# Reordering of TensorE work in the steady turn (split accumulation groups), and a late placement of the K product and residual add in the last B turn

A Trainium2 kernel in raw Bass, reviewed for correctness before it was run.

## The reference

~~~python
import numpy as np
import jax
import jax.numpy as jnp
def _softmax(x, axis=-1):
    return jax.nn.softmax(x, axis=axis)
def _gelu(x):
    return jax.nn.gelu(x, approximate=True)
def _silu(x):
    return jax.nn.silu(x)
def _sigmoid(x):
    return jax.nn.sigmoid(x)
def _layernorm(x, axis=-1, eps=1e-05):
    m = jnp.mean(x, axis=axis, keepdims=True)
    v = jnp.var(x, axis=axis, keepdims=True)
    return (x - m) / jnp.sqrt(v + eps)
def _scatter_add(tgt, idx, src, axis=0):
    return tgt.at[idx].add(src)
def _segment_sum(src, seg, n):
    return jax.ops.segment_sum(src, seg, n)
kernel_name = 'mk_adj_preln_d2_adj_r2_3ed6f8'
def setup_inputs(seed: int=0):
    np.random.seed(seed)
    _w = jnp.asarray
    def _rec_inputs():
        import jax
        import jax.numpy as jnp
        _gk = jax.random.key(seed)
        x = -0.0003929 + 0.9999 * jax.random.normal(jax.random.fold_in(_gk, 1), (32, 256, 512), jnp.float32)
        _a = jax.random.bernoulli(jax.random.fold_in(_gk, 2), 0.0078125, (256, 256))
        _a = jnp.logical_or(_a, jnp.swapaxes(_a, -1, -2))
        _a = jnp.logical_or(_a, jnp.eye(256, dtype=bool))
        _af = _a.astype(jnp.float32)
        _af = _af * jax.random.uniform(jax.random.fold_in(_gk, 3), (256, 256), jnp.float32, 0.05, 0.198159)
        adj = _af
        return (x, adj)
    x, adj = _rec_inputs()
    def _L0_gnn_setup():
        import jax, jax.numpy as jnp
        import numpy as np
        NEG_SLOPE = 0.01
        key = jax.random.key(seed)
        k1, k2, k3, k4, k5 = jax.random.split(key, 5)
        B, C, N, O = (32, 256, 512, 256)
        x = jax.random.normal(k1, (B, C, N), dtype=jnp.float32)
        wq = jax.random.normal(k2, (C,), dtype=jnp.float32) * (1.0 / np.sqrt(C))
        wk = jax.random.normal(k3, (C,), dtype=jnp.float32) * (1.0 / np.sqrt(C))
        wm = jax.random.normal(k4, (O, C), dtype=jnp.float32) * (1.0 / np.sqrt(C))
        bm = jax.random.normal(k5, (O,), dtype=jnp.float32) * 0.01
        return {'x': x, 'wq': wq, 'wk': wk, 'wm': wm, 'bm': bm}
    _L0_gnn_all = _L0_gnn_setup()
    _L0_gnn_in = {k: v for k, v in _L0_gnn_all.items() if k in ('wq', 'wk', 'bm')}
    del _L0_gnn_all
    def _L1_gnn_setup():
        import jax, jax.numpy as jnp
        import numpy as np
        EPS = 1e-08
        def _row_stochastic_causal(A, causal_mask):
            A = A * causal_mask
            deg = jnp.maximum(A.sum(axis=-1, keepdims=True), EPS)
            return A / deg
        key = jax.random.key(seed)
        k = jax.random.split(key, 5)
        B, N, D = (4, 1024, 512)
        s = 1.0 / np.sqrt(D)
        h = jax.random.normal(k[0], (B, N, D), dtype=jnp.float32)
        W_lang = jax.random.normal(k[1], (D, D), dtype=jnp.float32) * s
        W_grav = jax.random.normal(k[2], (D, D), dtype=jnp.float32) * s
        W_V = jax.random.normal(k[3], (D, D), dtype=jnp.float32) * s
        W_O = jax.random.normal(k[4], (D, D), dtype=jnp.float32) * s
        causal_mask = jnp.tril(jnp.ones((N, N), dtype=jnp.float32))
        gate_logit = jnp.zeros((), jnp.float32)
        log_sigma = jnp.zeros((), jnp.float32)
        return {'h': h, 'causal_mask': causal_mask, 'W_lang': W_lang, 'W_grav': W_grav, 'W_V': W_V, 'W_O': W_O, 'gate_logit': gate_logit, 'log_sigma': log_sigma}
    _L1_gnn_all = _L1_gnn_setup()
    _L1_gnn_in = {k: v for k, v in _L1_gnn_all.items() if k in ('W_lang', 'W_grav', 'W_V', 'W_O', 'gate_logit', 'log_sigma')}
    del _L1_gnn_all
    return {'x': x, 'adj': adj, 'L0_gnn_wq': _L0_gnn_in['wq'], 'L0_gnn_wk': _L0_gnn_in['wk'], 'L0_gnn_bm': _L0_gnn_in['bm'], 'L1_gnn_W_lang': _L1_gnn_in['W_lang'], 'L1_gnn_W_grav': _L1_gnn_in['W_grav'], 'L1_gnn_W_V': _L1_gnn_in['W_V'], 'L1_gnn_W_O': _L1_gnn_in['W_O'], 'L1_gnn_gate_logit': _L1_gnn_in['gate_logit'], 'L1_gnn_log_sigma': _L1_gnn_in['log_sigma']}
def reference(x, adj, L0_gnn_wq, L0_gnn_wk, L0_gnn_bm, L1_gnn_W_lang, L1_gnn_W_grav, L1_gnn_W_V, L1_gnn_W_O, L1_gnn_gate_logit, L1_gnn_log_sigma):
    import jax
    import jax.numpy as jnp
    def _L0_gnn_ref(x, wq, wk, wm, bm):
        import jax, jax.numpy as jnp
        import numpy as np
        NEG_SLOPE = 0.01
        q = jnp.einsum('c,bcn->bn', wq, x)
        k = jnp.einsum('c,bcn->bn', wk, x)
        scores = q[:, None, :] + k[:, :, None]
        scores = jnp.where(scores > 0, scores, NEG_SLOPE * scores)
        att = jax.nn.softmax(scores, axis=-1)
        agg = jnp.einsum('bcn,bmn->bcm', x, att)
        out = jnp.einsum('oc,bcm->bom', wm, agg) + bm[None, :, None]
        return jax.nn.relu(out)
    def _L1_gnn_ref(h, causal_mask, W_lang, W_grav, W_V, W_O, gate_logit, log_sigma):
        import jax, jax.numpy as jnp
        import numpy as np
        EPS = 1e-08
        def _row_stochastic_causal(A, causal_mask):
            A = A * causal_mask
            deg = jnp.maximum(A.sum(axis=-1, keepdims=True), EPS)
            return A / deg
        z_l = jnp.einsum('bnd,ed->bne', h, W_lang)
        z_g = jnp.einsum('bnd,ed->bne', h, W_grav)
        v = jnp.einsum('bnd,ed->bne', h, W_V)
        N = h.shape[-2]
        not_eye = 1.0 - jnp.eye(N, dtype=h.dtype)
        zn = z_l / jnp.maximum(jnp.linalg.norm(z_l, axis=-1, keepdims=True), EPS)
        A_l = jnp.maximum(jnp.einsum('bnd,bmd->bnm', zn, zn), 0.0) * not_eye
        sq = jnp.sum(z_g * z_g, axis=-1, keepdims=True)
        d2 = jnp.maximum(sq + jnp.swapaxes(sq, -1, -2) - 2.0 * jnp.einsum('bnd,bmd->bnm', z_g, z_g), 0.0)
        sigma = jnp.exp(log_sigma)
        A_g = jnp.exp(-d2 / (2.0 * sigma * sigma)) * not_eye
        K_l = _row_stochastic_causal(A_l, causal_mask)
        K_g = _row_stochastic_causal(A_g, causal_mask)
        w_l = jax.nn.sigmoid(gate_logit)
        K = w_l * K_l + (1.0 - w_l) * K_g
        out = jnp.einsum('bnm,bmd->bnd', K, v)
        return jnp.einsum('bnd,ed->bne', out, W_O)
    h = jnp.maximum(_layernorm(x, axis=-1), 0.0)
    x = x + _L0_gnn_ref(h, L0_gnn_wq, L0_gnn_wk, adj, L0_gnn_bm)
    h = jnp.maximum(_layernorm(x, axis=-1), 0.0)
    x = x + _L1_gnn_ref(h, adj, L1_gnn_W_lang, L1_gnn_W_grav, L1_gnn_W_V, L1_gnn_W_O, L1_gnn_gate_logit, L1_gnn_log_sigma)
    return x
_drawn_inputs = setup_inputs
def setup_inputs(seed=0):
    import zlib
    import numpy as np
    out = dict(_drawn_inputs(seed))
    spreads = {}
    factors = {'L0_gnn_wq': 8.0, 'L0_gnn_wk': 8.0, 'L0_gnn_bm': 6.229, 'L1_gnn_W_lang': 4.445}
    for name, (base, spread) in spreads.items():
        noise = np.random.default_rng([zlib.crc32(name.encode()), seed]).standard_normal(out[name].shape)
        drawn = base * np.exp(spread * noise) if base else spread * noise
        out[name] = jnp.asarray(drawn.astype(out[name].dtype))
    for name, factor in factors.items():
        out[name] = (out[name] * factor).astype(out[name].dtype)
    return out
~~~

## The kernel before

This version passed the check below.

Parts that the change does not touch are left out, as marked.

~~~python
from contextlib import ExitStack
import concourse.bass as bass
from concourse import mybir
P = 128
F32 = mybir.dt.float32
F32R = mybir.dt.float32r
ALU = mybir.AluOpType
ACT = mybir.ActivationFunctionType
AX_X = mybir.AxisListType.X
RMAX = bass.bass_isa.ReduceOp.max
SLOPE = 0.01
LN_EPS = 1e-5
EPS = 1e-8
def reached(eng, semaphore, count):
    if not (isinstance(count, int) and count <= 0):
        eng.wait_ge(semaphore, count)
def reached_apart(eng, semaphore, count, passed):
    eng.wait_ge(semaphore, count)
    if not isinstance(count, int):
        eng.sem_inc(passed, 1)
def program(nc, x, adj, wq, wk, bm, w_lang, w_grav, w_v, w_o, gate_logit, log_sigma, out):
    B, C, D = x.shape
    CT = C // P
    DT = D // P
    TRI = [max((d + 1) * P, 2 * P) for d in range(DT)]
    FOLD_ORDER = (0, 3, 1, 2)
    assert C == 2 * P and D == 4 * P and B % 2 == 0 and B >= 4
    x_v = x.rearrange("b (t p) d -> b p t d", p=P)
    out_v = out.rearrange("b (t p) d -> b p t d", p=P)
    with ExitStack() as ctx:
        def sb(name, shape, dt=F32):
            return ctx.enter_context(nc.sbuf_tensor(name, shape, dt))
        def sem(name):
            return ctx.enter_context(nc.semaphore(name))
# ... lines 35 to 50 left out
        tri_lo = sb("tri_lo", [P, 2, DT, D], F32R)
        wvo_hi = sb("wvo_hi", [P, DT, D], F32R)
        wvo_lo = sb("wvo_lo", [P, DT, D], F32R)
        xs = sb("xs", [P, 2, CT, D])
        x2 = sb("x2", [P, 2, CT, D])
# ... lines 56 to 87 left out
        rstd2 = sb("rstd2", [P, CT])
        ht_hi = sb("ht_hi", [P, DT, C], F32R)
        ht_lo = sb("ht_lo", [P, DT, C], F32R)
        t_hi = sb("t_hi", [P, 2, DT, C], F32R)
        t_lo = sb("t_lo", [P, 2, DT, C], F32R)
        y_gram = sb("y_gram", [P, 2, 2, CT, C])
        ys, gram = y_gram[:, 0], y_gram[:, 1]
# ... lines 95 to 107 left out
        bank = ctx.enter_context(nc.psum_tensor("bank", [P, 8, 512], F32))
        def as_weight(buffer):
            return buffer.rearrange("p a (t s) c -> p (a t) (s c)", s=2)
        w_slot = [[y_gram[:, part].rearrange("p k t c -> p k (t c)") for part in range(2)],
                  [lang_grav[:, :, :, :].rearrange("p a t c -> p a (t c)"), x2[:, 1]]]
        w_hi = [as_weight(t_hi[:, :, :, :]), wvo_hi]
        w_lo = [as_weight(t_lo[:, :, :, :]), wvo_lo]
        w_o_hi = [ht_hi[:, :, :].rearrange("p (t s) c -> p t (s c)", s=2), u_hi[:, :, :]]
        w_o_lo = [ht_lo[:, :, :].rearrange("p (t s) c -> p t (s c)", s=2), u_lo[:, :, :]]
        def tri_place(k, d):
            return bank[:, ((4, 4, 5, 6), (0, 0, 1, 3))[k][d], TRI[0] * (d == 1):TRI[0] * (d == 1) + TRI[d]]
# ... lines 119 to 164 left out
        r_rows_ready = sem("r_rows_ready")
        r_rows_copied = sem("r_rows_copied")
        att_made = sems("att_made", 2)
        att_hi_made = sems("att_hi_made", 2)
# ... lines 169 to 190 left out
        t_hi_made = [sems(f"t_hi_made_{k}", 2) for k in range(2)]
        t_split = [sems(f"t_split_{k}", 2) for k in range(2)]
        y_ready = sems("y_ready", 2)
        ys_copied = sems("ys_copied", 2)
        yt_ready = sems("yt_ready", 2)
# ... lines 196 to 213 left out
        k_made = sem("k_made")
        u_ready = sems("u_ready", 2)
        u_copied = sems("u_copied", 2)
        u_split = sems("u_split", 2)
        kt_ready = sem("kt_ready")
        kt_hi_made = sem("kt_hi_made")
        kt_split = sem("kt_split")
        agg_ready = sems("agg_ready", 2)
        out_made = sems("out_made", 2)
        def low_part(lo, full, hi, done):
            nc.vector.tensor_tensor(lo, full, hi.bitcast(F32), ALU.subtract).then_inc(done, 1)
        def product(dst, pairs, begins=True, ends=True):
            for n, ((lhs_hi, lhs_lo), (rhs_hi, rhs_lo)) in enumerate(pairs):
                nc.tensor.matmul(dst, lhs_lo, rhs_hi, start=(begins and n == 0), stop=False)
                nc.tensor.matmul(dst, lhs_hi, rhs_lo, start=False, stop=False)
                last = nc.tensor.matmul(dst, lhs_hi, rhs_hi, start=False, stop=(ends and n == len(pairs) - 1))
            return last
        def turns(eng, turn):
# ... lines 232 to 240 left out
        def which(i, half):
            if not isinstance(i, int):
                return True, True, True, True
            return tuple(0 <= i + half + ahead < B for ahead in (-1, 0, 1, 2))
        def opens(i):
            return isinstance(i, int) and i < 0
        def dma_count(i, half, ahead):
            return i * 8 + 16 * ((half + ahead) // 2 + 1)
        block = ctx.enter_context(nc.Block())
        @block.sync
        def _(sp):
# ... lines 252 to 264 left out
            def turn(i, half):
                has_k, has_b, _, has_n = which(i, half)
                if has_b and has_n:
                    for ct in range(CT):
                        sp.wait_ge(x2_made[ct], i + (half + 1))
                    sp.dma_start(xs[:, half], x_v[i + (half + 2)]).then_inc(x_loaded[half], 16)
                if has_k:
                    for ct in range(CT):
                        sp.wait_ge(out_made[ct], i + half)
                    sp.dma_start(out_v[i + (half - 1)], x2[:, 1 - half]).then_inc(stored[1 - half], 16)
            turns(sp, turn)
# ... lines 276 to 278 left out
        def _(pool):
# ... lines 280 to 309 left out
            def turn(i, half):
                _, has_b, has_a, has_n = which(i, half)
                b_count, a_count, n_count = i + (half + 1), i + (half + 2), i + (half + 3)
                if has_a:
# ... lines 314 to 318 left out
                    pool.wait_ge(r_split, a_count)
                    nc.gpsimd.tensor_tensor(r_diag[:], ident[:, None, :].to_broadcast([P, 2 * DT, P]),
                                            r_parts[:, :, None].bitcast(F32).to_broadcast([P, 2 * DT, P]),
                                            ALU.mult).then_inc(r_diag_made, 1)
                    pool.wait_ge(att_made[0], a_count)
# ... lines 324 to 340 left out
                if has_b:
# ... lines 342 to 353 left out
                    pool.wait_ge(cols_split, b_count)
                    nc.gpsimd.tensor_tensor(diag[:, 4:8, :], ident[:, None, :].to_broadcast([P, 4, P]),
                                            col_parts[:, 4:8, None].bitcast(F32).to_broadcast([P, 4, P]),
                                            ALU.mult).then_inc(row_diag_made[1], 1)
                if has_a:
# ... lines 359 to 371 left out
        def _(act):
# ... lines 373 to 416 left out
            def turn(i, half):
                has_k, has_b, has_a, has_n = which(i, half)
                k_count, b_count, a_count, n_count = i + half, i + (half + 1), i + (half + 2), i + (half + 3)
                def features_high(h):
                    act.wait_ge(ah_ready[h], a_count)
# ... lines 422 to 427 left out
                if has_b:
                    for h in (1, 0):
                        act.wait_ge(ht_ready[h], b_count)
                        nc.scalar.activation(ht_hi[:, 2 * h:2 * h + 2, :],
                                             bank[:, 4 + 3 * h, :].rearrange("p (t c) -> p t c", t=2),
                                             ACT.Relu).then_inc(ht_hi_made[h], 1)
# ... lines 434 to 441 left out
                def t_high(k, h):
                    act.wait_ge(t_ready[k][h], b_count)
                    nc.scalar.activation(t_hi[:, k, 2 * h:2 * h + 2, :],
                                         bank[:, 4 + 2 * k + h, :].rearrange("p (t c) -> p t c", t=2),
                                         ACT.Copy).then_inc(t_hi_made[k][h], 1)
                def copy_y(k):
                    act.wait_ge(y_ready[k], b_count)
                    nc.scalar.activation(ys[:, k], bank[:, 1 + k, :].rearrange("p (t c) -> p t c", t=CT),
                                         ACT.Copy).then_inc(ys_copied[k], 1)
                if has_b:
                    t_high(0, 1)
                if has_k:
                    act.wait_ge(kt_ready, k_count)
                    nc.scalar.activation(kt_hi[:], bank[:, 6, :].rearrange("p (t c) -> p t c", t=CT),
                                         ACT.Copy).then_inc(kt_hi_made, 1)
                if has_b:
                    t_high(0, 0)
                if has_a:
                    act.wait_ge(r_rows_ready, a_count)
                    nc.scalar.activation(r_rows[:], bank[:, 2, :], ACT.Copy).then_inc(r_rows_copied, 1)
                if opens(i):
                    tri_high(0)
# ... lines 464 to 496 left out
                if has_b:
# ... lines 498 to 502 left out
                    for ct in range(CT):
                        act.wait_ge(u_ready[ct], b_count)
                        nc.scalar.activation(u_hi[:, ct, :], bank[:, 1 + ct, :], ACT.Copy)
                        if has_a:
                            act.wait_ge(x2_made[ct], a_count)
                        nc.scalar.activation(msg[:, ct, :], bank[:, 1 + ct, :], ACT.Copy).then_inc(u_copied[ct], 1)
                if opens(i):
                    for n, d in enumerate(FOLD_ORDER):
                        act.wait_ge(wvo_ready, n + 1)
                        nc.scalar.activation(wvo_hi[:, d, :], bank[:, 4 + d, :], ACT.Copy).then_inc(wvo_hi_made, 1)
            turns(act, turn)
        @block.vector
        def _(dve):
# ... lines 516 to 540 left out
            def weight_low(k):
                for part in range(2):
                    rows = slice(2 * part, 2 * part + 2)
                    dve.wait_ge(w_hi_made[k], part + 1)
                    low_part(w_lo[k % 2][:, rows, :], w_slot[k % 2][part], w_hi[k % 2][:, rows, :], w_lo_made[k])
            def tri_low(k):
                dve.wait_ge(tri_hi_made[k], 1)
                for d in range(DT):
                    src = tri_place(k, d)
                    if d:
                        nc.vector.tensor_tensor(tri_lo[:, k, d, 0:d * P], src[:, 0:d * P],
                                                tri_hi[:, k, d, 0:d * P].bitcast(F32), ALU.subtract)
                    own_block = slice(d * P, (d + 1) * P)
                    last = nc.vector.scalar_tensor_tensor(out=tri_lo[:, k, d, own_block], in0=src[:, own_block],
                                                          scalar=0.5, in1=tri_hi[:, k, d, own_block].bitcast(F32),
# ... lines 556 to 558 left out
            dve.wait_ge(exp_made, 2)
            nc.vector.tensor_scalar(gate[:], gate[:], 1.0, None, ALU.add).then_inc(mix_made, 1)
            nc.vector.tensor_scalar(sigma[:], sigma[:], sigma[:, 0:1], -2.0, ALU.mult, ALU.mult).then_inc(mix_made, 1)
            dve.wait_ge(mix_made, 2)
# ... lines 563 to 571 left out
            def turn(i, half):
                has_k, has_b, has_a, has_n = which(i, half)
                k_count, b_count, a_count, n_count = i + half, i + (half + 1), i + (half + 2), i + (half + 3)
                def features_qk(h):
                    dve.wait_ge(ah_ready[1] if h else ah_hi_made[0], a_count)
                    nc.vector.tensor_copy(qk[:, 2 * h:2 * h + 2, :],
                                          bank[:, 2 * h:2 * h + 2, C:C + 2]).then_inc(qk_copied, 1)
                def features_low(h):
                    if h == 1:
                        dve.wait_ge(ah_hi_made[1], a_count)
                    low_part(ah_lo[:, 2 * h:2 * h + 2, :], bank[:, 2 * h:2 * h + 2, 0:C],
                             ah_hi[:, 2 * h:2 * h + 2, :], ah_split[h])
                if has_k:
                    dve.wait_ge(grav_made, k_count)
                    nc.vector.tensor_tensor(deg[:, 0:2], deg[:, 0:2], cols[:, 0:2], ALU.mult).then_inc(deg_scaled, 1)
                    dve.wait_ge(deg_scaled, k_count)
                    nc.vector.tensor_scalar(deg[:], deg[:], EPS, None, ALU.max).then_inc(deg_clamped, 1)
                    dve.wait_ge(deg_clamped, k_count)
                    nc.vector.tensor_tensor(coef[:, 0:2], mix[:, 0:2], cols[:, 0:2], ALU.mult)
                    nc.vector.reciprocal(deg[:], deg[:]).then_inc(deg_inverted, 1)
                def nodes_low(h):
                    dve.wait_ge(ht_hi_made[h], b_count)
                    nc.vector.scalar_tensor_tensor(
                        out=ht_lo[:, 2 * h:2 * h + 2, :],
                        in0=bank[:, 4 + 3 * h, :].rearrange("p (t c) -> p t c", t=2), scalar=0.0,
                        in1=ht_hi[:, 2 * h:2 * h + 2, :].bitcast(F32),
                        op0=ALU.max, op1=ALU.subtract).then_inc(ht_split[h], 1)
                if has_b:
                    nodes_low(1)
                if has_a:
                    features_qk(0)
                if has_k:
                    dve.wait_ge(deg_inverted, k_count)
                    nc.vector.tensor_tensor(deg[:], deg[:], coef[:], ALU.mult).then_inc(deg_mixed, 1)
                if has_b:
                    nodes_low(0)
                if has_a:
                    features_qk(1)
                    dve.wait_ge(qk_copied, a_count * 2)
                    nc.vector.reduce_max(q_part[:], qk[:, :, 0], AX_X).then_inc(q_part_made, 1)
                if has_k:
                    dve.wait_ge(deg_mixed, k_count)
                    for ct in range(CT):
                        last = nc.vector.tensor_scalar(grav[:, ct, :], grav[:, ct, :], deg[:, 2 + ct:3 + ct], None,
                                                       ALU.mult)
                    last.then_inc(grav_scaled, 1)
                if has_a:
                    dve.wait_ge(q_max_made, a_count)
                    nc.vector.tensor_scalar(q_off[:], qk[:, :, 0], q_max[:, 0:1], None, ALU.subtract)
                    nc.vector.tensor_scalar(k_pos[:], qk[:, :, 1], q_max[:, 0:1], 0.0, ALU.add,
                                            ALU.max).then_inc(qk_off_made, 1)
                if has_k:
                    dve.wait_ge(grav_scaled, k_count)
                    for ct in range(CT):
                        last = nc.vector.scalar_tensor_tensor(
                            out=lang[:, ct, :], in0=lang[:, ct, :], scalar=deg[:, ct:ct + 1], in1=grav[:, ct, :],
                            op0=ALU.mult, op1=ALU.add)
                    last.then_inc(k_made, 1)
                if has_a:
                    features_low(0)
                    features_low(1)
                if opens(i):
                    weight_low(1)
                def t_low(k, h):
                    dve.wait_ge(t_hi_made[k][h], b_count)
                    low_part(t_lo[:, k, 2 * h:2 * h + 2, :],
                             bank[:, 4 + 2 * k + h, :].rearrange("p (t c) -> p t c", t=2),
                             t_hi[:, k, 2 * h:2 * h + 2, :], t_split[k][h])
                if has_b:
                    t_low(0, 1)
                if has_k:
                    dve.wait_ge(kt_hi_made, k_count)
                    low_part(kt_lo[:], bank[:, 6, :].rearrange("p (t c) -> p t c", t=CT), kt_hi[:], kt_split)
                if has_b:
                    t_low(0, 0)
                if has_a:
                    dve.wait_ge(r_rows_copied, a_count)
                    for n in range(DT):
                        last = nc.vector.tensor_scalar(att[:, n, :], r_rows[:], att_c[:, n:n + 1], att_a[:, n:n + 1],
                                                       ALU.mult, ALU.max)
                        if n % 2:
                            last.then_inc(att_made[n // 2], 1)
                if opens(i):
                    tri_low(0)
                if has_b:
                    t_low(1, 1)
                if has_k:
                    for ct in range(CT):
                        dve.wait_ge(agg_ready[ct], k_count)
                        nc.vector.tensor_tensor(x2[:, 1 - half, ct, :], bank[:, ct, :], x2[:, 1 - half, ct, :],
                                                ALU.add).then_inc(out_made[ct], 1)
                if has_a:
                    dve.wait_ge(att_hi_made[0], a_count)
                    low_part(att_lo[:, 0:2, :], att[:, 0:2, :], att_hi[:, 0:2, :], att_split[0])
                if has_n:
                    norm_stats(half, dma_count(i, half, 2))
                if has_b:
                    t_low(1, 0)
                if has_n:
                    aggregate(stats1, mv1, stats1_made, mv1_made, n_count)
                if has_a:
                    dve.wait_ge(att_hi_made[1], a_count)
                    low_part(att_lo[:, 2, :], att[:, 2, :], att_hi[:, 2, :], att_split[1])
                    if opens(i):
                        weight_low(2)
                        tri_low(1)
                    dve.wait_ge(sum_ready, a_count)
                    nc.vector.reciprocal(inv_sum[:], bank[:, 7, :]).then_inc(inv_sum_made, 1)
                def scale_messages(ct):
                    dve.wait_ge(msg_ready[ct], a_count)
                    nc.vector.tensor_tensor(msg[:, ct, :], bank[:, 5 + ct, :], inv_sum[:],
                                            ALU.mult).then_inc(msg_scaled[ct], 1)
                if has_b:
                    for k in range(2):
                        dve.wait_ge(yt_ready[k], b_count)
                        nc.vector.tensor_tensor(gram[:, k], bank[:, 3 + k, :].rearrange("p (t c) -> p t c", t=CT),
                                                ys[:, k], ALU.add).then_inc(gram_made[k], 1)
                    for k in range(2):
                        dve.wait_ge(gram_made[k], b_count)
                        for ct in range(CT):
                            last = nc.vector.scalar_tensor_tensor(
                                out=own[:, 2 * k + ct, :], in0=gram[:, k, ct, ct * P:(ct + 1) * P], scalar=1.0, in1=ident[:],
                                op0=ALU.mult, op1=ALU.mult, accum_out=cols[:, 2 * k + ct:2 * k + ct + 1])
                    last.then_inc(sq_made, 1)
                if has_a:
                    dve.wait_ge(inv_sum_made, a_count)
                    scale_messages(0)
                if has_b:
                    dve.wait_ge(cols_hi_made, b_count)
                    nc.vector.tensor_tensor(diag[:, 0:4, :], ident[:, None, :].to_broadcast([P, 4, P]),
                                            col_parts[:, 0:4, None].bitcast(F32).to_broadcast([P, 4, P]),
                                            ALU.mult).then_inc(row_diag_made[0], 1)
                if opens(i):
                    for t in range(DT):
                        dve.wait_ge(wo_hi_made, t + 1)
                        low_part(w_o_lo[t // 2][:, t % 2, :], bank[:, t, :], w_o_hi[t // 2][:, t % 2, :], wo_split)
                if has_a:
                    scale_messages(1)
                if has_b:
                    dve.wait_ge(rows_ready, b_count)
                    rows = bank[:, 0, :].rearrange("p (k c) -> p k c", k=2)
                    nc.vector.tensor_scalar(g_bias[:], cols[:, 2:4], neg_rate[:, 0:1], None, ALU.mult)
                    nc.vector.scalar_tensor_tensor(
                        out=grav[:], in0=gram[:, 1], scalar=-2.0, in1=rows[:, 1:2, :].to_broadcast([P, CT, C]),
                        op0=ALU.mult, op1=ALU.add).then_inc(dist_made, 1)
                if has_a:
                    par = (half + 1) % 2
                    dve.wait_ge(msg_made[1], a_count)
                    reached(dve, stored[par], dma_count(i, half, -1))
                    nc.vector.tensor_tensor(x2[:, par, 1, :], xs[:, par, 1, :], msg[:, 1, :],
                                            ALU.add).then_inc(x2_made[1], 1)
                    statistics(x2[:, par], stats2, stats2_made, lambda ct: dve.wait_ge(x2_made[ct], a_count))
                    aggregate(stats2, mv2, stats2_made, mv2_made, a_count)
                if has_b:
                    nc.vector.scalar_tensor_tensor(
                        out=lang[:], in0=gram[:, 0], scalar=0.0, in1=rows[:, 0:1, :].to_broadcast([P, CT, C]),
                        op0=ALU.max, op1=ALU.mult).then_inc(relu_made, 1)
                if has_a:
                    dve.wait_ge(rstd2_made, a_count)
                    for ct in range(CT):
                        last = nc.vector.tensor_scalar(normed[:, ct, :], x2[:, par, ct, :], mv2[:, ct, 0:1],
                                                       rstd2[:, ct:ct + 1], ALU.subtract, ALU.mult)
                    last.then_inc(normed_made, 1)
                if has_b:
                    dve.wait_ge(relu_made, b_count)
                    for ct in range(CT):
                        last = nc.vector.scalar_tensor_tensor(
# ... lines 739 to 747 left out
                if opens(i):
                    for n, d in enumerate(FOLD_ORDER):
                        dve.wait_ge(wvo_hi_made, n + 1)
                        low_part(wvo_lo[:, d, :], bank[:, 4 + d, :], wvo_hi[:, d, :], wvo_split)
            turns(dve, turn)
        @block.tensor
        def _(pe):
            def turned(dst, src, done=None):
                last = nc.tensor.transpose(dst, src, ident[:])
                if done is not None:
                    last.then_inc(done, 1)
            pe.wait_ge(ident_made, 2)
            pe.wait_ge(consts_made, 2)
            pe.wait_ge(adj_loaded, 16)
            for c in range(CT):
                for o in range(CT):
                    turned(bank[:, 7, (c * CT + o) * P:(c * CT + o + 1) * P], adj_rows[:, o, c * P:(c + 1) * P],
                           adj_turned if c == o == CT - 1 else None)
            pe.wait_ge(adj_lo_made, 2)
            def triangle(k):
# ... lines 768 to 770 left out
                        pe.wait_ge(ah_split[h], 1)
                for d in range(DT):
                    last = product(tri_place(k, d),
                                   [((w_hi[k][:, t, d * P:(d + 1) * P], w_lo[k][:, t, d * P:(d + 1) * P]),
                                     (w_hi[k][:, t, 0:TRI[d]], w_lo[k][:, t, 0:TRI[d]])) for t in range(DT)])
                last.then_inc(tri_ready[k], 1)
            def turn_w_o():
                pe.wait_ge(tri_split[1], 1)
                pe.wait_ge(r_rows_copied, 1)
                pe.wait_ge(w_loaded[3], 32)
                for t in range(DT):
                    for e in range(DT):
                        turned(bank[:, t, e * P:(e + 1) * P], w_slot[1][e // 2][:, e % 2, t * P:(t + 1) * P],
                               wo_turned if e == DT - 1 else None)
            def fold_weights():
                pe.wait_ge(w_lo_made[2], 2)
                pe.wait_ge(wo_split, DT)
                pe.wait_ge(msg_scaled[0], 1)
                for n, d in enumerate(FOLD_ORDER):
                    if n == 2:
                        pe.wait_ge(msg_scaled[1], 1)
                    product(bank[:, 4 + d, :],
                            [((w_hi[0][:, t, d * P:(d + 1) * P], w_lo[0][:, t, d * P:(d + 1) * P]),
                              (w_o_hi[t // 2][:, t % 2, :], w_o_lo[t // 2][:, t % 2, :])) for t in range(DT)]).then_inc(wvo_ready, 1)
            def turn(i, half):
                has_k, has_b, has_a, _ = which(i, half)
                k_count, b_count, a_count = i + half, i + (half + 1), i + (half + 2)
                def features(h):
                    for n in range(2 * h, 2 * h + 2):
                        nodes = slice(n * P, (n + 1) * P)
                        last = product(bank[:, n, 0:C + 2],
                                       [((h1_hi[:, c, nodes], h1_lo[:, c, nodes]),
                                         (adj_t_hi[:, c, :], adj_t_lo[:, c, :])) for c in range(CT)])
                    last.then_inc(ah_ready[h], 1)
                def tri_product(k, e):
                    h, s = e // 2, e % 2
                    last = product(bank[:, 4 + 2 * k + h, s * C:(s + 1) * C],
                                   [((tri_hi[:, k, d, e * P:(e + 1) * P], tri_lo[:, k, d, e * P:(e + 1) * P]),
                                     (ht_hi[:, d, :], ht_lo[:, d, :])) for d in range(e, DT)])
                    if s == 0:
                        last.then_inc(t_ready[k][h], 1)
                def spread(dst, diagonals):
                    nc.tensor.matmul(dst, ones[:], diagonals[:, 4:8, :].rearrange("p t n -> p (t n)"),
                                     start=True, stop=False)
                    return nc.tensor.matmul(dst, ones[:], diagonals[:, 0:4, :].rearrange("p t n -> p (t n)"),
                                            start=False, stop=True)
                def y_product(k):
                    for t in range(CT):
                        nodes = slice(t * P, (t + 1) * P)
                        last = product(bank[:, 1 + k, t * C:(t + 1) * C],
                                       [((t_hi[:, k, e, nodes], t_lo[:, k, e, nodes]),
                                         (ht_hi[:, e, :], ht_lo[:, e, :])) for e in range(DT)])
                    last.then_inc(y_ready[k], 1)
                def turn_y(k):
                    pe.wait_ge(ys_copied[k], b_count)
                    for t in range(CT):
                        for s in range(CT):
                            turned(bank[:, 3 + k, (t * CT + s) * P:(t * CT + s + 1) * P],
                                   ys[:, k, s, t * P:(t + 1) * P], yt_ready[k] if t == s == CT - 1 else None)
                def messages(ct, first, last):
                    outs = slice(ct * P, (ct + 1) * P)
                    return product(bank[:, 5 + ct, :],
                                   [((ah_hi[:, n, outs], ah_lo[:, n, outs]),
                                     (att_hi[:, n, :], att_lo[:, n, :])) for n in range(first, last)],
                                   begins=first == 0, ends=last == DT)
                def mixed_nodes():
                    for t in range(CT):
                        nodes = slice(t * P, (t + 1) * P)
                        product(bank[:, 1 + t, :],
                                [((ht_hi[:, d, nodes], ht_lo[:, d, nodes]),
                                  (wvo_hi[:, d, :], wvo_lo[:, d, :])) for d in range(DT)]).then_inc(u_ready[t], 1)
                if has_a:
                    pe.wait_ge(h1_split, a_count)
                    if has_k:
                        pe.wait_ge(relu_made, k_count)
                        pe.wait_ge(u_copied[0], k_count)
                    features(0)
                if has_b:
                    pe.wait_ge(normed_made, b_count)
                    if isinstance(i, int) and i + half == 0:
                        pe.wait_ge(wvo_split, DT)
                    for h in (1, 0):
                        for s in range(2):
                            d = 2 * h + s
                            for t in range(CT):
                                turned(bank[:, 4 + 3 * h, (s * CT + t) * P:(s * CT + t + 1) * P],
                                       normed[:, t, d * P:(d + 1) * P], ht_ready[h] if s == t == 1 else None)
                if has_a:
                    if has_k:
                        pe.wait_ge(u_copied[1], k_count)
                    features(1)
                if opens(i):
                    triangle(0)
                if has_b:
                    pe.wait_ge(ht_split[1], b_count)
                    tri_product(0, 3)
                    tri_product(0, 2)
                    pe.wait_ge(ht_split[0], b_count)
                    tri_product(0, 1)
                    tri_product(0, 0)
                if has_k:
                    pe.wait_ge(k_made, k_count)
                    for t in range(CT):
                        for s in range(CT):
                            turned(bank[:, 6, (t * CT + s) * P:(t * CT + s + 1) * P],
                                   lang[:, s, t * P:(t + 1) * P], kt_ready if t == s == CT - 1 else None)
                if has_b:
                    tri_product(1, 3)
                    tri_product(1, 2)
                if has_a:
                    pe.wait_ge(r_diag_made, a_count)
                    pe.wait_ge(ah_split[1], a_count)
                    spread(bank[:, 2, :], r_diag).then_inc(r_rows_ready, 1)
                if opens(i):
                    triangle(1)
                if has_k:
                    pe.wait_ge(kt_split, k_count)
                    pe.wait_ge(u_split[1], k_count)
                    if has_a:
                        pe.wait_ge(ah_split[0], a_count)
                    for t in range(CT):
                        nodes = slice(t * P, (t + 1) * P)
                        product(bank[:, t, :],
                                [((kt_hi[:, m, nodes], kt_lo[:, m, nodes]),
                                  (u_hi[:, m, :], u_lo[:, m, :])) for m in range(CT)]).then_inc(agg_ready[t], 1)
                if has_b:
                    tri_product(1, 1)
                    tri_product(1, 0)
                    for h in range(2):
                        pe.wait_ge(t_split[0][h], b_count)
                    if has_k:
                        pe.wait_ge(out_made[1], k_count)
                    y_product(0)
                    pe.wait_ge(t_split[1][1], b_count)
                if has_a:
                    pe.wait_ge(sum_split, a_count)
                    nc.tensor.matmul(bank[:, 7, :], ones[:], sum_lo[:], start=True, stop=False)
                    nc.tensor.matmul(bank[:, 7, :], ones[:], sum_hi[:], start=False, stop=True).then_inc(sum_ready, 1)
                if has_b:
                    pe.wait_ge(t_split[1][0], b_count)
                    if has_a:
                        pe.wait_ge(r_rows_copied, a_count)
                    y_product(1)
                    turn_y(0)
                if opens(i):
                    pe.wait_ge(tri_split[0], 1)
                if has_a:
                    pe.wait_ge(att_split[0], a_count)
                    messages(0, 0, 1)
                if has_b:
                    turn_y(1)
                if has_a:
                    pe.wait_ge(att_split[1], a_count)
                    pe.wait_ge(att_tail_split, a_count)
                    messages(0, 1, DT).then_inc(msg_ready[0], 1)
                    if opens(i):
                        turn_w_o()
                    messages(1, 0, DT).then_inc(msg_ready[1], 1)
                if has_b:
                    if not has_a:
                        mixed_nodes()
                    for part in range(2):
                        pe.wait_ge(row_diag_made[part], b_count)
                    spread(bank[:, 0, :], diag).then_inc(rows_ready, 1)
                    if has_a:
                        mixed_nodes()
                if opens(i):
                    fold_weights()
            turns(pe, turn)
_INS = ["x", "adj", "L0_gnn_wq", "L0_gnn_wk", "L0_gnn_bm", "L1_gnn_W_lang", "L1_gnn_W_grav", "L1_gnn_W_V",
        "L1_gnn_W_O", "L1_gnn_gate_logit", "L1_gnn_log_sigma"]
def kernel(**inputs):
    import numpy as _np
    import concourse.bacc as _bacc
    from concourse import mybir as _mybir
    from concourse.bass_utils import run_bass_kernel_spmd as _run
    nc = _bacc.Bacc("TRN2", target_bir_lowering=False, num_devices=1)
    arrays, args = {}, []
    for name in _INS:
        a = _np.ascontiguousarray(inputs[name])
        if a.ndim == 0:
            a = a.reshape(1)
        arrays[f"in_{name}"] = a
        args.append(nc.dram_tensor(f"in_{name}", a.shape, _mybir.dt.from_np(a.dtype), kind="ExternalInput").ap())
    shape = inputs["x"].shape
    args.append(nc.dram_tensor("out_x", shape, _mybir.dt.float32, kind="ExternalOutput").ap())
    program(nc, *args)
    r = _run(nc, [arrays], core_ids=[0])
    return r.results[0]["out_x"]
~~~

## The change

The change fills TensorE stalls. The last chunk of `tri_product(0, 0)` now follows the transposes of K, and the first chunk of `y_product(1)` is issued before the wait on `sum_split`, so the PE has work in hand around those points. In the one turn that still has a B stage but no A stage, the aggregation `K @ u` and the residual add move behind the Gram products through `k_late`, which takes them off the critical path. `mixed_nodes` is inlined after the row spread in every turn.

~~~diff
--- before.py
+++ after.py
@@ -654,13 +654,16 @@
                 if opens(i):
                     tri_low(0)
                 if has_b:
                     t_low(1, 1)
-                if has_k:
+                k_late = has_k and has_b and not has_a
+                def add_residual():
                     for ct in range(CT):
                         dve.wait_ge(agg_ready[ct], k_count)
                         nc.vector.tensor_tensor(x2[:, 1 - half, ct, :], bank[:, ct, :], x2[:, 1 - half, ct, :],
                                                 ALU.add).then_inc(out_made[ct], 1)
+                if has_k and not k_late:
+                    add_residual()
                 if has_a:
                     dve.wait_ge(att_hi_made[0], a_count)
                     low_part(att_lo[:, 0:2, :], att[:, 0:2, :], att_hi[:, 0:2, :], att_split[0])
                 if has_n:
@@ -700,8 +703,10 @@
                     dve.wait_ge(cols_hi_made, b_count)
                     nc.vector.tensor_tensor(diag[:, 0:4, :], ident[:, None, :].to_broadcast([P, 4, P]),
                                             col_parts[:, 0:4, None].bitcast(F32).to_broadcast([P, 4, P]),
                                             ALU.mult).then_inc(row_diag_made[0], 1)
+                if k_late:
+                    add_residual()
                 if opens(i):
                     for t in range(DT):
                         dve.wait_ge(wo_hi_made, t + 1)
                         low_part(w_o_lo[t // 2][:, t % 2, :], bank[:, t, :], w_o_hi[t // 2][:, t % 2, :], wo_split)
@@ -801,27 +806,30 @@
                         last = product(bank[:, n, 0:C + 2],
                                        [((h1_hi[:, c, nodes], h1_lo[:, c, nodes]),
                                          (adj_t_hi[:, c, :], adj_t_lo[:, c, :])) for c in range(CT)])
                     last.then_inc(ah_ready[h], 1)
-                def tri_product(k, e):
+                def tri_product(k, e, first=None, last_d=DT):
                     h, s = e // 2, e % 2
+                    first = e if first is None else first
                     last = product(bank[:, 4 + 2 * k + h, s * C:(s + 1) * C],
                                    [((tri_hi[:, k, d, e * P:(e + 1) * P], tri_lo[:, k, d, e * P:(e + 1) * P]),
-                                     (ht_hi[:, d, :], ht_lo[:, d, :])) for d in range(e, DT)])
-                    if s == 0:
+                                     (ht_hi[:, d, :], ht_lo[:, d, :])) for d in range(first, last_d)],
+                                   begins=first == e, ends=last_d == DT)
+                    if s == 0 and last_d == DT:
                         last.then_inc(t_ready[k][h], 1)
                 def spread(dst, diagonals):
                     nc.tensor.matmul(dst, ones[:], diagonals[:, 4:8, :].rearrange("p t n -> p (t n)"),
                                      start=True, stop=False)
                     return nc.tensor.matmul(dst, ones[:], diagonals[:, 0:4, :].rearrange("p t n -> p (t n)"),
                                             start=False, stop=True)
-                def y_product(k):
-                    for t in range(CT):
-                        nodes = slice(t * P, (t + 1) * P)
-                        last = product(bank[:, 1 + k, t * C:(t + 1) * C],
-                                       [((t_hi[:, k, e, nodes], t_lo[:, k, e, nodes]),
-                                         (ht_hi[:, e, :], ht_lo[:, e, :])) for e in range(DT)])
-                    last.then_inc(y_ready[k], 1)
+                def y_product(k, t, first, last_e):
+                    nodes = slice(t * P, (t + 1) * P)
+                    last = product(bank[:, 1 + k, t * C:(t + 1) * C],
+                                   [((t_hi[:, k, e, nodes], t_lo[:, k, e, nodes]),
+                                     (ht_hi[:, e, :], ht_lo[:, e, :])) for e in range(first, last_e)],
+                                   begins=first == 0, ends=last_e == DT)
+                    if t == CT - 1 and last_e == DT:
+                        last.then_inc(y_ready[k], 1)
                 def turn_y(k):
                     pe.wait_ge(ys_copied[k], b_count)
                     for t in range(CT):
                         for s in range(CT):
@@ -832,14 +840,8 @@
                     return product(bank[:, 5 + ct, :],
                                    [((ah_hi[:, n, outs], ah_lo[:, n, outs]),
                                      (att_hi[:, n, :], att_lo[:, n, :])) for n in range(first, last)],
                                    begins=first == 0, ends=last == DT)
-                def mixed_nodes():
-                    for t in range(CT):
-                        nodes = slice(t * P, (t + 1) * P)
-                        product(bank[:, 1 + t, :],
-                                [((ht_hi[:, d, nodes], ht_lo[:, d, nodes]),
-                                  (wvo_hi[:, d, :], wvo_lo[:, d, :])) for d in range(DT)]).then_inc(u_ready[t], 1)
                 if has_a:
                     pe.wait_ge(h1_split, a_count)
                     if has_k:
                         pe.wait_ge(relu_made, k_count)
@@ -866,25 +868,27 @@
                     tri_product(0, 3)
                     tri_product(0, 2)
                     pe.wait_ge(ht_split[0], b_count)
                     tri_product(0, 1)
-                    tri_product(0, 0)
+                    tri_product(0, 0, 0, DT - 1)
                 if has_k:
                     pe.wait_ge(k_made, k_count)
                     for t in range(CT):
                         for s in range(CT):
                             turned(bank[:, 6, (t * CT + s) * P:(t * CT + s + 1) * P],
                                    lang[:, s, t * P:(t + 1) * P], kt_ready if t == s == CT - 1 else None)
                 if has_b:
+                    tri_product(0, 0, DT - 1, DT)
                     tri_product(1, 3)
                     tri_product(1, 2)
                 if has_a:
                     pe.wait_ge(r_diag_made, a_count)
                     pe.wait_ge(ah_split[1], a_count)
                     spread(bank[:, 2, :], r_diag).then_inc(r_rows_ready, 1)
                 if opens(i):
                     triangle(1)
-                if has_k:
+                k_late = has_k and has_b and not has_a
+                def k_product():
                     pe.wait_ge(kt_split, k_count)
                     pe.wait_ge(u_split[1], k_count)
                     if has_a:
                         pe.wait_ge(ah_split[0], a_count)
@@ -892,49 +896,62 @@
                         nodes = slice(t * P, (t + 1) * P)
                         product(bank[:, t, :],
                                 [((kt_hi[:, m, nodes], kt_lo[:, m, nodes]),
                                   (u_hi[:, m, :], u_lo[:, m, :])) for m in range(CT)]).then_inc(agg_ready[t], 1)
-                if has_b:
+                if has_k and not k_late:
+                    k_product()
+                if has_b:
+                    if k_late:
+                        pe.wait_ge(kt_split, k_count)
                     tri_product(1, 1)
                     tri_product(1, 0)
                     for h in range(2):
                         pe.wait_ge(t_split[0][h], b_count)
-                    if has_k:
+                    if has_k and not k_late:
                         pe.wait_ge(out_made[1], k_count)
-                    y_product(0)
+                    for t in range(CT):
+                        y_product(0, t, 0, DT)
                     pe.wait_ge(t_split[1][1], b_count)
+                    pe.wait_ge(t_split[1][0], b_count)
+                    if has_a:
+                        pe.wait_ge(r_rows_copied, a_count)
+                    y_product(1, 0, 0, 1)
                 if has_a:
                     pe.wait_ge(sum_split, a_count)
                     nc.tensor.matmul(bank[:, 7, :], ones[:], sum_lo[:], start=True, stop=False)
                     nc.tensor.matmul(bank[:, 7, :], ones[:], sum_hi[:], start=False, stop=True).then_inc(sum_ready, 1)
                 if has_b:
-                    pe.wait_ge(t_split[1][0], b_count)
-                    if has_a:
-                        pe.wait_ge(r_rows_copied, a_count)
-                    y_product(1)
+                    y_product(1, 0, 1, DT)
+                    y_product(1, 1, 0, DT)
                     turn_y(0)
                 if opens(i):
                     pe.wait_ge(tri_split[0], 1)
                 if has_a:
                     pe.wait_ge(att_split[0], a_count)
                     messages(0, 0, 1)
                 if has_b:
                     turn_y(1)
+                if k_late:
+                    k_product()
                 if has_a:
                     pe.wait_ge(att_split[1], a_count)
                     pe.wait_ge(att_tail_split, a_count)
                     messages(0, 1, DT).then_inc(msg_ready[0], 1)
                     if opens(i):
                         turn_w_o()
                     messages(1, 0, DT).then_inc(msg_ready[1], 1)
                 if has_b:
-                    if not has_a:
-                        mixed_nodes()
                     for part in range(2):
                         pe.wait_ge(row_diag_made[part], b_count)
+                    if k_late:
+                        for t in range(CT):
+                            pe.wait_ge(out_made[t], k_count)
                     spread(bank[:, 0, :], diag).then_inc(rows_ready, 1)
-                    if has_a:
-                        mixed_nodes()
+                    for t in range(CT):
+                        nodes = slice(t * P, (t + 1) * P)
+                        product(bank[:, 1 + t, :],
+                                [((ht_hi[:, d, nodes], ht_lo[:, d, nodes]),
+                                  (wvo_hi[:, d, :], wvo_lo[:, d, :])) for d in range(DT)]).then_inc(u_ready[t], 1)
                 if opens(i):
                     fold_weights()
             turns(pe, turn)
 _INS = ["x", "adj", "L0_gnn_wq", "L0_gnn_wk", "L0_gnn_bm", "L1_gnn_W_lang", "L1_gnn_W_grav", "L1_gnn_W_V",
~~~

## The check

The check is the build for the chip, then a run in the instruction-level simulator with its race detector on. The run must end, and the outputs must be finite and agree with the reference within bounds. The ways it can end:

A. it passes
B. a data race: two accesses to the same memory (SBUF, PSUM or DRAM) that nothing orders, a PSUM bank conflict among them
C. a semaphore race: a wait that different increments can meet, or an increment or clear that is not ordered with a wait and can change what the wait sees
D. deadlock or hang: instructions wait on each other for ever, whether the build finds the cycle, the simulator stops, or the run times out
E. NaN or inf turns up in an output or on the way
F. wrong values: finite, but they differ from the reference by more than the check allows
G. a read of memory that was never written or still holds another tile's data, or an access out of bounds
H. the build refuses the kernel: no space, an operand or instruction that the hardware rules do not allow, or a check of the builder such as low-precision accumulation
I. the chip stops the program with an error

## The review, before the run

**When `k_late` holds.** `has_k and has_b and not has_a` needs `i + half == B - 1`, so it holds only in turn 31. In the hardware loop `which` returns four True values, so `k_late` is False there. Turn 32 has only the K stage and takes the early path.

**Split `tri_product(0, 0)` (bank 4, columns 0:C).**
- The first part has `begins=first == e` true and `ends` false. The second has `first=3, e=0`, so it starts nothing and stops the group.
- Only the second part increments `t_ready[0][0]`, so there is still one increment per turn.
- The transposes in between write bank 6. By the Trainium skill's page on PSUM, a start flag clears bits only in its own bank, so the open group survives.
- `tri_product(0, 1)`, the other half of bank 4, is finished before the start.
- The PE now waits for `k_made` with this group open. DVE signals `k_made` before `t_low(0, 0)`, and ACT takes `kt_hi` before `t_high(0, 0)`. There is no cycle.

**Split `y_product(1)` (bank 2).**
- The issue order is t=0 e=0, the sum in bank 7, t=0 e=1..3, then t=1. The t=1 start comes after t=0 has stopped, so no partial sum is lost.
- `y_ready[k]` rises once, at `t == CT - 1 and last_e == DT`.
- Both `t_split[1]` waits and `r_rows_copied` come before the first write to bank 2.

**`t_split[1][0]` is now waited before the sum matmul.** A deadlock would need `t_low(1, 0)` to depend on `sum_ready`. DVE waits for `sum_ready` only after `t_low(1, 0)`. What precedes it is `agg_ready`, `att_hi_made[0]` and the x load, and none of these needs this turn's sum. Some ACT and Pool lines are not shown, but anything there that used `inv_sum_made` ahead of `t_high(1, 0)` would already have hung.

**Turn 31, banks 1 and 2 (least trust).** The old code passed `u_split[1]` and `out_made[1]` before `y_product(0)`; the new code does not.
- The pending readers are ACT's `u_hi` and `msg` copies of turn 30.
- The PE still waits for `t_split[0][h]` at count 32. DVE raises it after `t_hi_made[0][h]`, which ACT raises in turn 31, after those copies in its in-order stream.
- The accepted code already counts a later increment as completion of an earlier ACT instruction: the `u_hi` copy has no increment of its own, and `u_copied` comes from the `msg` copy. The WAR is ordered.

**Turn 31, bank 6.** `tri_product(1, 1)` overwrites the transposed K. The new `pe.wait_ge(kt_split, k_count)` replaces the wait that moved away with `k_product`.

**Turn 31, late `k_product` (banks 0 and 1).**
- Bank 1 was read by `copy_y(0)`; `turn_y(0)` waited for `ys_copied[0]`.
- Bank 0 was last read by DVE up to `relu_made` of turn 30, which precedes `kt_split` of turn 31 in DVE order.
- `u_hi` is rewritten only after `u_ready`, which follows `k_product` on the PE. `kt_hi` is rewritten only after the next `kt_ready`.

**Turn 31, after the residual add.** The spread into bank 0 and the mixed nodes into bank 1 follow `pe.wait_ge(out_made[t], k_count)` for both t. Bank 2 is free after `ys_copied[1]`.

**Turn 31, liveness.** DVE emits gram, `sq_made` and `diag` before `add_residual()`, and waits for `rows_ready` after it. The PE emits `turn_y(1)`, `k_product`, the waits for `row_diag_made` and `out_made`, then the spread. The chain is acyclic.

**Counts.** `out_made[ct]` and `agg_ready[t]` still rise once per K stage: 31 in turn 31 and 32 in turn 32. SP's wait of `i + half` matches, and the x2 store still waits for both halves.

**Turn 32.** `k_product` waits for `kt_split` and `u_split[1]` at 32, which covers banks 0 and 1.

**Numerics, shapes, first turns.** The operands and the accumulation order inside each group are unchanged. Opening turns without a B stage skip the split code. In turn 0 the two parts of `tri_product(0, 0)` simply run back to back.

Chances: A 0.92, B 0.03, C 0.01, D 0.02, E 0.002, F 0.01, G 0.003, H 0.004, I 0.001.

Forecast: A

## The result

The version passed the check.

## An earlier try

An earlier version of this change failed with a data race:

~~~text
PsumBankConflict: PSUM bank conflict (core 0): Activation READ(bank) and the earlier PE WRITE(bank) both use PSUM bank 6, partitions 0-31, and nothing orders them: the earlier instruction is PE instruction #7016 and engine Activation is only synchronized with PE instructions through #6997. Two engines may not access one 2048-byte PSUM bank within the same 32-partition quadrant at the same time, reads included and whether or not their bytes overlap (here partitions 0-127 on PE and 0-127 on Activation): the bank is one single-ported RAM per partition and the hardware does not arbitrate. On trn2 the NEFF runs to completion and NRT reports TRAINIUM_NC_ERROR_TYPE_PSUM_COLLISION (NRT_EXEC_COMPLETED_WITH_ERR, code 1004), a colliding read can return corrupted data and a colliding Activation or DVE write is mostly dropped; measured for every pairing of a PE write, an Activation read or write and a DVE read or write in one block, clean across quadrants and across banks. Order the two with a semaphore wait, or put them on different banks. (neuron-cc's scheduler fences such pairs, in a pass concourse does not run; Tile serializes the accesses to each PSUM bank.)
[cut]
~~~

From that version to this one:

~~~diff
--- before.py
+++ after.py
@@ -894,18 +894,20 @@
                         pe.wait_ge(ah_split[0], a_count)
                     for t in range(CT):
                         nodes = slice(t * P, (t + 1) * P)
                         product(bank[:, t, :],
                                 [((kt_hi[:, m, nodes], kt_lo[:, m, nodes]),
                                   (u_hi[:, m, :], u_lo[:, m, :])) for m in range(CT)]).then_inc(agg_ready[t], 1)
                 if has_k and not k_late:
                     k_product()
                 if has_b:
+                    if k_late:
+                        pe.wait_ge(kt_split, k_count)
                     tri_product(1, 1)
                     tri_product(1, 0)
                     for h in range(2):
                         pe.wait_ge(t_split[0][h], b_count)
                     if has_k and not k_late:
                         pe.wait_ge(out_made[1], k_count)
                     for t in range(CT):
                         y_product(0, t, 0, DT)
                     pe.wait_ge(t_split[1][1], b_count)
~~~

## Why

The run passed. The riskiest places are the turns where work was moved past an existing wait.

**Bank 6 in the last B turn.** With `B` = 32, `k_late` holds only at `i + half` = 31.
- PE transposes K into bank 6 and raises `kt_ready`. ACT then reads the bank into `kt_hi`. DVE reads it after `dve.wait_ge(kt_hi_made, k_count)` and raises `kt_split`.
- `tri_product(1, 1)` and `tri_product(1, 0)` write the same bank, since 4 + 2·1 + 0 = 6.
- The old order was safe because `k_product`'s code, with its wait on `kt_split`, stood before them. Moving that code moved the wait as well.
- The line `if k_late:` / `pe.wait_ge(kt_split, k_count)` puts it back. One wait covers both readers, because DVE's increment follows ACT's.

The earlier try decides this point. It lacked only those two lines and failed with a bank 6 conflict between an ACT read and a PE write. The count fits if each matmul call takes one number and #6997 is the last K transpose:
- 3 matmuls finish `tri_product(0, 0)`, 3 make `tri_product(1, 3)` and 6 make `tri_product(1, 2)`, ending at #7009.
- `tri_product(1, 1)` is then #7010 to #7018, so #7016 is its seventh.

The message does not name the reading instruction. That it is the `kt_hi` copy is inferred from this count and from `act.wait_ge(kt_ready, k_count)`.

**Banks 0 and 1 around the late product.**
- `turn_y(0)` waits for `ys_copied[0]`, so bank 1 has been read before `k_product` writes it.
- The two waits `pe.wait_ge(out_made[t], k_count)` hold back the spread into bank 0 and the mixed nodes into bank 1 until the residual add has read both.
- Without them, nothing would order PE's writes after DVE's reads (not run).

**Banks 1 and 2 without the old waits.** In this turn `y_product` no longer follows `u_split[1]`. It still follows `t_split[0][h]` at `b_count`, which DVE raises after ACT's `t_hi_made`. ACT raises that after its copies of the previous turn, in program order.

**Moving both sides together.** Suppose DVE had kept the residual add before `t_low(1, 0)`.
- DVE would wait for `agg_ready[0]` ahead of raising `t_split[1][0]`.
- PE waits for `t_split[1][0]` ahead of the late `k_product`, which raises `agg_ready[0]`.
- Neither could move (not run). The matching `k_late` on DVE avoids this. The add also stands before `dve.wait_ge(rows_ready, b_count)`, which PE can satisfy only after `out_made`.

**Split groups.** `begins=first == e` and `ends=last_d == DT` give one start and one stop per group.
- `tri_product(0, 1)` in bank 4 is complete before `tri_product(0, 0)` opens, and the transposes in between use bank 6.
- `y_product(1, 1, 0, DT)` starts only after `y_product(1, 0, 1, DT)` has ended. Had it started between the two parts, its start flag would have cleared the bits of bank 2, and the later part would have overwritten the first chunk. The Trainium skill's page "PSUM — Partial Sum Buffer" describes this (not run).
- Each `t_ready[k][h]` and `y_ready[k]` still rises once per turn with a B stage, at the end of the last group in its bank.

**Not settled.** No run drops the `out_made` waits, moves one side alone or interleaves starts. No timing is shown, so whether stalls shrank is unknown.

## On a chip

The pass shows ordering and values in the simulator; no chip run is shown, and neither speed nor results on silicon were measured. The skill's PSUM page says a bank collision on trn2 ends with status 1004 and can corrupt reads, which is what the bank 6 wait guards against.

## The review in hindsight

The forecast of A was right. The step that decided it is the bank 6 paragraph: "`tri_product(1, 1)` overwrites the transposed K. The new `pe.wait_ge(kt_split, k_count)` replaces the wait that moved away with `k_product`." The earlier try failed at that bank with those two lines absent, so the review had found the place where the change could break.

The place it trusted least, banks 1 and 2 in turn 31, held by the chain it gave, through `t_split[0][h]` back to ACT's program order.

One closing argument was narrower than it looked. For the unprinted ACT and Pool lines, it says that anything that "used `inv_sum_made` ahead of `t_high(1, 0)` would already have hung". That is sound for `inv_sum_made`, because DVE runs `t_low(1, 0)` before making it. It does not cover a direct wait on `sum_ready` there: the old order raised `sum_ready` without needing `t_split[1][0]`, and the new order needs it. The passing run closes that gap; the printed lines do not.

## What to carry to other kernels

When a block of work moves later, list the waits inside it and ask which instructions left behind depended on them; here a `kt_split` wait meant for `k_product` also protected bank 6 for the products after it. Check this in the edge turns, where only some stages run, because a condition such as `k_late` changes the order there alone. When an accumulation group is split, check that no other start flag falls in the same PSUM bank and quadrant before the group ends.
